# Late layers: new slot order for the edge-weight slabs, and an earlier load for part of the second slab

A Trainium2 kernel in raw Bass, reviewed for correctness before it was run.

## The reference

~~~python
import numpy as np
import jax
import jax.numpy as jnp
def _softmax(x, axis=-1):
    return jax.nn.softmax(x, axis=axis)
def _gelu(x):
    return jax.nn.gelu(x, approximate=True)
def _silu(x):
    return jax.nn.silu(x)
def _sigmoid(x):
    return jax.nn.sigmoid(x)
def _layernorm(x, axis=-1, eps=1e-05):
    m = jnp.mean(x, axis=axis, keepdims=True)
    v = jnp.var(x, axis=axis, keepdims=True)
    return (x - m) / jnp.sqrt(v + eps)
def _scatter_add(tgt, idx, src, axis=0):
    return tgt.at[idx].add(src)
def _segment_sum(src, seg, n):
    return jax.ops.segment_sum(src, seg, n)
kernel_name = 'mk_gnn_preln_d4_gnn_r32_11d26d'
def setup_inputs(seed: int=0):
    np.random.seed(seed)
    _w = jnp.asarray
    def _rec_inputs():
        import jax
        import jax.numpy as jnp
        _gk = jax.random.key(seed)
        x = -0.000202 + 1 * jax.random.normal(jax.random.fold_in(_gk, 1), (3125, 128), jnp.float32)
        _s = jax.random.randint(jax.random.fold_in(_gk, 2), (50000,), 0, 3125, jnp.int32)
        _d = jax.random.randint(jax.random.fold_in(_gk, 3), (50000,), 0, 3125, jnp.int32)
        _loop = jnp.arange(3125, dtype=jnp.int32)
        src = jnp.concatenate([_s, _d, _loop])
        dst = jnp.concatenate([_d, _s, _loop])
        _o = jnp.argsort(dst, stable=True)
        src = src[_o]
        dst = dst[_o]
        edge_attr_32 = 0.000196303 + 1.00016 * jax.random.normal(jax.random.fold_in(_gk, 11), (103125, 32), jnp.float32)
        edge_weight = jax.random.uniform(jax.random.fold_in(_gk, 13), (103125,), jnp.float32, 0.0, 0.999999)
        return (x, src, dst, edge_attr_32, edge_weight)
    x, src, dst, edge_attr_32, edge_weight = _rec_inputs()
    def _L0_gnn_setup():
        import jax, jax.numpy as jnp
        import numpy as np
        N, E = (50000, 25000)
        NODE_DIM, EDGE_DIM, HIDDEN_DIM = (128, 32, 128)
        LN_EPS = 1e-05
        key = jax.random.key(seed)
        ks = jax.random.split(key, 10)
        def lin(k, fan_in, fan_out):
            bound = 1.0 / np.sqrt(fan_in)
            kw, kb = jax.random.split(k)
            W = jax.random.uniform(kw, (fan_out, fan_in), jnp.float32, -bound, bound)
            b = jax.random.uniform(kb, (fan_out,), jnp.float32, -bound, bound)
            return (W, b)
        x = jax.random.normal(ks[0], (N, NODE_DIM), jnp.float32)
        edge_index = jax.random.randint(ks[1], (2, E), 0, N, jnp.int64)
        edge_attr = jax.random.normal(ks[2], (E, EDGE_DIM), jnp.float32)
        W1, b1 = lin(ks[3], 2 * NODE_DIM + EDGE_DIM, HIDDEN_DIM)
        W2, b2 = lin(ks[4], HIDDEN_DIM, HIDDEN_DIM)
        Wu, bu = lin(ks[5], HIDDEN_DIM, NODE_DIM)
        gamma = jnp.ones((NODE_DIM,), jnp.float32)
        beta = jnp.zeros((NODE_DIM,), jnp.float32)
        return {'x': x, 'edge_attr': edge_attr, 'W1': W1, 'b1': b1, 'W2': W2, 'b2': b2, 'Wu': Wu, 'bu': bu, 'gamma': gamma, 'beta': beta, 'edge_index': edge_index}
    _L0_gnn_all = _L0_gnn_setup()
    _L0_gnn_in = {k: v for k, v in _L0_gnn_all.items() if k in ('W1', 'b1', 'W2', 'b2', 'Wu', 'bu', 'gamma', 'beta')}
    del _L0_gnn_all
    def _L1_gnn_setup():
        import jax, jax.numpy as jnp
        import numpy as np
        N_NODES = 50000
        N_EDGES = 25000
        F_IN = 128
        HIDDEN = 256
        MID = 48
        EMB = 128
        def _sage_conv(h, src, dst, Wl, Wr, b, n):
            agg = jax.ops.segment_sum(h[src], dst, num_segments=n)
            deg = jax.ops.segment_sum(jnp.ones_like(src, h.dtype), dst, num_segments=n)
            mean = agg / jnp.maximum(deg, 1.0)[:, None]
            return mean @ Wl.T + h @ Wr.T + b
        key = jax.random.key(seed)
        ks = jax.random.split(key, 10)
        x = jax.random.normal(ks[0], (N_NODES, F_IN), dtype=jnp.float32)
        edge_index = jax.random.randint(ks[1], (2, N_EDGES), 0, N_NODES, dtype=jnp.int32)
        def lin(k, out_d, in_d):
            s = 1.0 / np.sqrt(in_d)
            return jax.random.uniform(k, (out_d, in_d), jnp.float32, -s, s)
        return {'x': x, 'edge_index': edge_index, 'W1l': lin(ks[2], HIDDEN, F_IN), 'W1r': lin(ks[3], HIDDEN, F_IN), 'b1': jnp.zeros((HIDDEN,), jnp.float32), 'W2l': lin(ks[4], MID, HIDDEN), 'W2r': lin(ks[5], MID, HIDDEN), 'b2': jnp.zeros((MID,), jnp.float32), 'W3l': lin(ks[6], EMB, MID), 'W3r': lin(ks[7], EMB, MID), 'b3': jnp.zeros((EMB,), jnp.float32)}
    _L1_gnn_all = _L1_gnn_setup()
    _L1_gnn_in = {k: v for k, v in _L1_gnn_all.items() if k in ('W1l', 'W1r', 'b1', 'W2l', 'W2r', 'b2', 'W3l', 'W3r', 'b3')}
    del _L1_gnn_all
    def _L2_gnn_setup():
        import jax, jax.numpy as jnp
        import numpy as np
        EPS = 1e-12
        NUM_LAYERS = 3
        def _l2norm(v):
            n = jnp.linalg.norm(v, axis=-1, keepdims=True)
            return v / jnp.maximum(n, EPS)
        key = jax.random.key(seed)
        ks = jax.random.split(key, 6)
        N, E, D = (3125, 625000, 128)
        x = jax.random.normal(ks[0], (N, D), dtype=jnp.float32)
        edge_index = jax.random.randint(ks[1], (2, E), 0, N, dtype=jnp.int64)
        Wl = jax.random.normal(ks[2], (NUM_LAYERS, D, D), dtype=jnp.float32) * 0.05
        bl = jax.random.normal(ks[3], (NUM_LAYERS, D), dtype=jnp.float32) * 0.05
        Wr = jax.random.normal(ks[4], (NUM_LAYERS, D, D), dtype=jnp.float32) * 0.05
        return {'x': x, 'edge_index': edge_index, 'Wl': Wl, 'bl': bl, 'Wr': Wr}
    _L2_gnn_all = _L2_gnn_setup()
    _L2_gnn_in = {k: v for k, v in _L2_gnn_all.items() if k in ('Wl', 'bl', 'Wr')}
    del _L2_gnn_all
    def _L3_gnn_setup():
        import jax, jax.numpy as jnp
        import numpy as np
        N_NODES = 3125
        def gcn_conv(x, src, dst, w, W, b):
            n = x.shape[0]
            deg = jax.ops.segment_sum(w, dst, num_segments=n)
            dinv = jnp.where(deg > 0, jax.lax.rsqrt(deg), 0.0)
            norm = dinv[src] * w * dinv[dst]
            h = x @ W
            msg = h[src] * norm[:, None]
            out = jax.ops.segment_sum(msg, dst, num_segments=n)
            return out + b
        key = jax.random.key(seed)
        k1, k2, k3, k4, k5, k6, k7 = jax.random.split(key, 7)
        n, e = (N_NODES, 50000)
        fin, fhid, fout = (128, 128, 128)
        x = jax.random.normal(k1, (n, fin), dtype=jnp.float32)
        edge_index = jax.random.randint(k2, (2, e), 0, n, dtype=jnp.int64)
        edge_weight = jax.random.uniform(k3, (e,), dtype=jnp.float32)
        W1 = jax.random.normal(k4, (fin, fhid), dtype=jnp.float32) / np.sqrt(fin)
        b1 = jnp.zeros((fhid,), dtype=jnp.float32)
        W2 = jax.random.normal(k5, (fhid, fout), dtype=jnp.float32) / np.sqrt(fhid)
        b2 = jnp.zeros((fout,), dtype=jnp.float32)
        return {'x': x, 'edge_index': edge_index, 'edge_weight': edge_weight, 'W1': W1, 'b1': b1, 'W2': W2, 'b2': b2}
    _L3_gnn_all = _L3_gnn_setup()
    _L3_gnn_in = {k: v for k, v in _L3_gnn_all.items() if k in ('W1', 'b1', 'W2', 'b2')}
    del _L3_gnn_all
    return {'x': x, 'src': src, 'dst': dst, 'edge_attr_32': edge_attr_32, 'edge_weight': edge_weight, 'L0_gnn_W1': _L0_gnn_in['W1'], 'L0_gnn_b1': _L0_gnn_in['b1'], 'L0_gnn_W2': _L0_gnn_in['W2'], 'L0_gnn_b2': _L0_gnn_in['b2'], 'L0_gnn_Wu': _L0_gnn_in['Wu'], 'L0_gnn_bu': _L0_gnn_in['bu'], 'L0_gnn_gamma': _L0_gnn_in['gamma'], 'L0_gnn_beta': _L0_gnn_in['beta'], 'L1_gnn_W1l': _L1_gnn_in['W1l'], 'L1_gnn_W1r': _L1_gnn_in['W1r'], 'L1_gnn_b1': _L1_gnn_in['b1'], 'L1_gnn_W2l': _L1_gnn_in['W2l'], 'L1_gnn_W2r': _L1_gnn_in['W2r'], 'L1_gnn_b2': _L1_gnn_in['b2'], 'L1_gnn_W3l': _L1_gnn_in['W3l'], 'L1_gnn_W3r': _L1_gnn_in['W3r'], 'L1_gnn_b3': _L1_gnn_in['b3'], 'L2_gnn_Wl': _L2_gnn_in['Wl'], 'L2_gnn_bl': _L2_gnn_in['bl'], 'L2_gnn_Wr': _L2_gnn_in['Wr'], 'L3_gnn_W1': _L3_gnn_in['W1'], 'L3_gnn_b1': _L3_gnn_in['b1'], 'L3_gnn_W2': _L3_gnn_in['W2'], 'L3_gnn_b2': _L3_gnn_in['b2']}
def reference(x, src, dst, edge_attr_32, edge_weight, L0_gnn_W1, L0_gnn_b1, L0_gnn_W2, L0_gnn_b2, L0_gnn_Wu, L0_gnn_bu, L0_gnn_gamma, L0_gnn_beta, L1_gnn_W1l, L1_gnn_W1r, L1_gnn_b1, L1_gnn_W2l, L1_gnn_W2r, L1_gnn_b2, L1_gnn_W3l, L1_gnn_W3r, L1_gnn_b3, L2_gnn_Wl, L2_gnn_bl, L2_gnn_Wr, L3_gnn_W1, L3_gnn_b1, L3_gnn_W2, L3_gnn_b2):
    import jax
    import jax.numpy as jnp
    def _L0_gnn_ref(x, edge_attr, W1, b1, W2, b2, Wu, bu, gamma, beta, edge_index):
        import jax, jax.numpy as jnp
        import numpy as np
        N, E = (50000, 25000)
        NODE_DIM, EDGE_DIM, HIDDEN_DIM = (128, 32, 128)
        LN_EPS = 1e-05
        src, dst = (edge_index[0], edge_index[1])
        msg_input = jnp.concatenate([x[src], x[dst], edge_attr], axis=-1)
        h = jax.nn.relu(msg_input @ W1.T + b1)
        messages = h @ W2.T + b2
        agg = jax.ops.segment_sum(messages, dst, num_segments=x.shape[0])
        upd = jax.nn.relu(agg @ Wu.T + bu)
        y = x + upd
        mean = jnp.mean(y, axis=-1, keepdims=True)
        var = jnp.mean(jnp.square(y - mean), axis=-1, keepdims=True)
        return (y - mean) * jax.lax.rsqrt(var + LN_EPS) * gamma + beta
    def _L1_gnn_ref(x, edge_index, W1l, W1r, b1, W2l, W2r, b2, W3l, W3r, b3):
        import jax, jax.numpy as jnp
        import numpy as np
        N_NODES = 50000
        N_EDGES = 25000
        F_IN = 128
        HIDDEN = 256
        MID = 48
        EMB = 128
        def _sage_conv(h, src, dst, Wl, Wr, b, n):
            agg = jax.ops.segment_sum(h[src], dst, num_segments=n)
            deg = jax.ops.segment_sum(jnp.ones_like(src, h.dtype), dst, num_segments=n)
            mean = agg / jnp.maximum(deg, 1.0)[:, None]
            return mean @ Wl.T + h @ Wr.T + b
        src, dst = (edge_index[0], edge_index[1])
        n = x.shape[0]
        h = jax.nn.relu(_sage_conv(x, src, dst, W1l, W1r, b1, n))
        h = jax.nn.relu(_sage_conv(h, src, dst, W2l, W2r, b2, n))
        return _sage_conv(h, src, dst, W3l, W3r, b3, n)
    def _L2_gnn_ref(x, edge_index, Wl, bl, Wr):
        import jax, jax.numpy as jnp
        import numpy as np
        EPS = 1e-12
        NUM_LAYERS = 3
        def _l2norm(v):
            n = jnp.linalg.norm(v, axis=-1, keepdims=True)
            return v / jnp.maximum(n, EPS)
        N = x.shape[0]
        src = edge_index[0]
        dst = edge_index[1]
        ones = jnp.ones((dst.shape[0], 1), dtype=x.dtype)
        cnt = jax.ops.segment_sum(ones, dst, num_segments=N)
        denom = jnp.maximum(cnt, 1.0)
        for i in range(NUM_LAYERS):
            msg = x[src]
            agg = jax.ops.segment_sum(msg, dst, num_segments=N) / denom
            agg = _l2norm(agg)
            out = agg @ Wl[i].T + bl[i]
            out = out + _l2norm(x) @ Wr[i].T
            x = jax.nn.relu(out) if i != NUM_LAYERS - 1 else out
        return x
    def _L3_gnn_ref(x, edge_index, edge_weight, W1, b1, W2, b2):
        import jax, jax.numpy as jnp
        import numpy as np
        N_NODES = 3125
        def gcn_conv(x, src, dst, w, W, b):
            n = x.shape[0]
            deg = jax.ops.segment_sum(w, dst, num_segments=n)
            dinv = jnp.where(deg > 0, jax.lax.rsqrt(deg), 0.0)
            norm = dinv[src] * w * dinv[dst]
            h = x @ W
            msg = h[src] * norm[:, None]
            out = jax.ops.segment_sum(msg, dst, num_segments=n)
            return out + b
        n = x.shape[0]
        loop = jnp.arange(n, dtype=edge_index.dtype)
        src = jnp.concatenate([edge_index[0], loop])
        dst = jnp.concatenate([edge_index[1], loop])
        w = jnp.concatenate([edge_weight, jnp.ones((n,), dtype=edge_weight.dtype)])
        h = gcn_conv(x, src, dst, w, W1, b1)
        h = jax.nn.relu(h)
        return gcn_conv(h, src, dst, w, W2, b2)
    edge_index = jnp.stack([src, dst])
    h = jnp.maximum(_layernorm(x, axis=-1), 0.0)
    x = x + _L0_gnn_ref(h, edge_attr_32, L0_gnn_W1, L0_gnn_b1, L0_gnn_W2, L0_gnn_b2, L0_gnn_Wu, L0_gnn_bu, L0_gnn_gamma, L0_gnn_beta, edge_index)
    h = jnp.maximum(_layernorm(x, axis=-1), 0.0)
    x = x + _L1_gnn_ref(h, edge_index, L1_gnn_W1l, L1_gnn_W1r, L1_gnn_b1, L1_gnn_W2l, L1_gnn_W2r, L1_gnn_b2, L1_gnn_W3l, L1_gnn_W3r, L1_gnn_b3)
    h = jnp.maximum(_layernorm(x, axis=-1), 0.0)
    x = x + _L2_gnn_ref(h, edge_index, L2_gnn_Wl, L2_gnn_bl, L2_gnn_Wr)
    h = jnp.maximum(_layernorm(x, axis=-1), 0.0)
    x = x + _L3_gnn_ref(h, edge_index, edge_weight, L3_gnn_W1, L3_gnn_b1, L3_gnn_W2, L3_gnn_b2)
    return x
_drawn_inputs = setup_inputs
def setup_inputs(seed=0):
    import zlib
    import numpy as np
    out = dict(_drawn_inputs(seed))
    spreads = {'L0_gnn_gamma': (1.0, 0.2),
     'L0_gnn_beta': (0.0, 0.1),
     'L1_gnn_b1': (0.0, 0.484),
     'L1_gnn_b2': (0.0, 0.1),
     'L1_gnn_b3': (0.0, 0.1),
     'L3_gnn_b1': (0.0, 0.1),
     'L3_gnn_b2': (0.0, 0.1)}
    factors = {'edge_weight': 4.787, 'L0_gnn_bu': 4.443}
    for name, (base, spread) in spreads.items():
        noise = np.random.default_rng([zlib.crc32(name.encode()), seed]).standard_normal(out[name].shape)
        drawn = base * np.exp(spread * noise) if base else spread * noise
        out[name] = jnp.asarray(drawn.astype(out[name].dtype))
    for name, factor in factors.items():
        out[name] = (out[name] * factor).astype(out[name].dtype)
    return out
~~~

## The kernel before

This version passed the check below.

Parts that the change does not touch are left out, as marked.

~~~python
import math
from contextlib import ExitStack
import concourse.bass as bass
from concourse import mybir
F32 = mybir.dt.float32
F16 = mybir.dt.float16
BF16 = mybir.dt.bfloat16
F8 = mybir.dt.float8e4
I32 = mybir.dt.int32
ALU = mybir.AluOpType
ACT = mybir.ActivationFunctionType
AX = mybir.AxisListType
P = 128
N = 3125
E = 103125
D = 128
ED = 32
NT = (N + P - 1) // P
NPAD = NT * P
W = 16
J = (N + W - 1) // W
NCOL = J * W
CH = 5
BLK = CH * P
MB = 4
GE = MB * P
MG = -(-E // GE)
QUAD = 4
QE = QUAD * GE
QUADS = -(-MG // QUAD)
EPAD = QUADS * QE
CP = EPAD // P
BLOCKS = EPAD // P
USED = -(-E // P)
BT = 8
BR = BLOCKS // BT
BAND = 64
EDGE = 24
NKEY = W * NT
FAR = 4000
REC = 8
R_KEY, R_D25, R_LO, R_W1, R_W2, R_W, R_UNUSED, R_SRC = range(REC)
UP = 2048.0
PAIR = 2
PAIRS = W // PAIR
PKEY = PAIR * NT
PCOLS = -(-(J * PAIRS + 1) // P)
PWINS = PCOLS * P
PARTS_OF_ROW = 4
SPAN = CP // PARTS_OF_ROW
WRAP = 32
A_KEY, A_LO, A_W1, A_W2 = range(4)
OUTSIDE = 1000.0
S_EA, S_W = 8.0, 64.0
S_MSG = S_EA * S_W
MSG_MOST = 110.0
W1C_MOST = 900.0
EA_MOST = 7000.0
COUNT_MOST = 16.0
F16_ROOM = 16384.0
W_MOST = 30.0
GT = 4
G = (NT + GT - 1) // GT
FIRST_TILE = [c * NT // G + (c * NT % G > 0) for c in range(G + 1)]
WG = GT * P // W
SLABS = 3
H1, M2 = 2 * D, 48
H_FIRST = NT * NCOL - NT * 2 * D
LN_EPS = 1e-5
# ... lines 70 to 76 left out
def columns_of(c):
    return FIRST_TILE[c] * P, min(FIRST_TILE[c + 1] * P, NCOL)
def windows_of(c):
    return columns_of(c)[0] // W, columns_of(c)[1] // W
def linker(eng, sem):
# ... lines 82 to 90 left out
class Carver:
    def __init__(self, buffer):
        self.flat = buffer[:, :, :].rearrange("p t n -> p (t n)")
        self.at = 0
    def __call__(self, name, shape, dt):
        size = 2 if dt in (F16, BF16) else 4
        count = math.prod(shape[1:])
        at = self.at
        self.at += -(-count * size // 64) * 32
        flat = self.flat[0:shape[0], at:at + count * size // 2]
        if dt is not F16:
            flat = flat.bitcast(dt)
        axes = [f"a{i}" for i in range(len(shape) - 1)]
        sizes = {a: n for a, n in zip(axes[1:], shape[2:])}
        return flat.rearrange(f"p ({' '.join(axes)}) -> p {' '.join(axes)}", **sizes) if len(axes) > 1 else flat
def prepare(nc, new, d):
# ... lines 107 to 566 left out
def edge_pass(nc, new, d):
    NS, NPRE, NPG, NAB = 3, 2, 5, 8
    with ExitStack() as ctx:
        carve = d["carve"]
        carve.at = -(-NT * NCOL // 2 // 32) * 32
        sb = carve
        def own(name, shape, dt):
            return ctx.enter_context(nc.sbuf_tensor(name, shape, dt))
# ... lines 575 to 586 left out
        hot_key = sb("hot_key", [P, 2, PAIRS, 3, PKEY], F16)
        aw_out = own("aw_out", [P, 3, NKEY], F32)
        iota_band = sb("iota_band", [P, BAND], F16)
        iota_lo = sb("iota_lo", [P, P], F16)
# ... lines 591 to 598 left out
        over = sb("count_over", [P, J], F32)
        over_of = sb("over_of", [P, NKEY], F16)
        last = sb("flag_parts", [P, 8], F32)
        h0 = sb("tail_h0", [P, 2, D], F32)
# ... lines 603 to 637 left out
        def every_row(row, n):
            return row.rearrange("p (a e o) -> p a e o", a=1, o=2).broadcast_to([P, n, row.shape[1] // 2, 2])
        def every_column(column, width):
            return column.rearrange("p a (e o) -> p a e o", e=1).broadcast_to([P, column.shape[1], width // 2, 2])
        def groups_of_quad(q):
            return min(QUAD, MG - q * QUAD)
# ... lines 644 to 661 left out
        LAST = 9
# ... lines 663 to 666 left out
        with nc.Block() as block:
            @block.sync
            def _(sp):
# ... lines 670 to 693 left out
                def store_weights(r):
                    sp.wait_ge(adj_out, r + 1)
                    sp.dma_start(d["aw"][r], aw_out[:, r % 3, :]).then_inc(aw_stored[r % 3], 16)
                def load_tail_weights():
                    sp.dma_start(w2, d["L0_W2"]).then_inc(tail_w_in, 16)
# ... lines 699 to 1134 left out
def crowded_edge_pass(nc, new, d):
    R = -(-E // BLK)
    STEPS = 10
    with ExitStack() as ctx:
        def sb(name, shape, dt):
            return ctx.enter_context(nc.sbuf_tensor("any_" + name, shape, dt))
# ... lines 1141 to 1153 left out
        hot_lo = sb("hot_lo", [P, CH, 4, P], BF16)
        hot_key = sb("hot_key", [P, CH, NKEY], BF16)
        matrix = sb("matrix", [P, 2, NKEY], F32)
        agg_win = sb("agg_win", [P, W], F32)
        deg_win = sb("deg_win", [4, W], F32)
# ... lines 1159 to 1161 left out
        iota_lo = sb("iota_lo", [P, P], BF16)
        iota_key = sb("iota_key", [P, NKEY], F16)
        consts, w_in, loaded, gathered = sem("consts"), sem("w_in"), sem("loaded"), sem("gathered")
        hots, multiplied, relued, sums = sem("hots"), sem("multiplied"), sem("relued"), sem("sums")
# ... lines 1166 to 1171 left out
        with nc.Block() as block:
            @block.sync
            def _(sp):
                with sp.If(d["crowded"]["SP"] >= 1):
# ... lines 1176 to 1178 left out
                    with sp.Fori(0, J) as j:
# ... lines 1180 to 1190 left out
                        sp.dma_start(d["counts"][bass.ds(j, 1)].rearrange("a p k -> p (a k)"),
                                     matrix[:, 0]).then_inc(stored, 16)
                        sp.dma_start(d["aw"][bass.ds(j, 1)].rearrange("a p k -> p (a k)"),
                                     matrix[:, 1]).then_inc(stored, 16)
                        sp.dma_start(d["agg"][:, bass.ds(j * W, W)], agg_win[:, :]).then_inc(stored, 16)
# ... lines 1196 to 1199 left out
            def _(pool):
                with pool.If(d["crowded"]["Pool"] >= 1):
                    for out, pattern, base, rows in (
                            (key0, [[NKEY, J]], 0, 0), (dst_of, [[W, J]], -ED, 1), (iota_d, [[NT, W]], 0, 0),
                            (iota_lo, [[1, P]], 0, 0), (iota_key, [[1, NKEY]], 0, 0)):
                        nc.gpsimd.iota(out[:, :], pattern, base=base, channel_multiplier=rows,
                                       allow_small_or_imprecise_dtypes=True).then_inc(consts, 1)
# ... lines 1207 to 1223 left out
            def _(dve):
                def block_of(j, n):
# ... lines 1226 to 1264 left out
                    for q in range(2):
                        link(nc.vector.tensor_tensor(
                            matrix[:, q].rearrange("p (t w) -> p t w", w=W), matrix[:, q].rearrange(
                                "p (t w) -> p t w", w=W),
                            psum[:, 2 * q, 0:NKEY].rearrange("p (w t) -> p t w", t=NT), ALU.add))
                    assert steps[0] == STEPS
                    await_count(dve, sums, n + 1)
# ... lines 1272 to 1285 left out
            def _(pe):
                with pe.If(d["crowded"]["PE"] >= 1):
                    with pe.Fori(0, J) as j:
                        with pe.Fori(0, R) as r:
                            n = j * R + r
                            await_count(pe, hots, n + 1)
                            for k in range(CH):
                                nc.tensor.matmul(psum[:, 0, 0:NKEY], hot_lo[:, k, 0, :], hot_key[:, k, :],
                                                 start=(k == 0), stop=(k == CH - 1))
                            for k in range(CH):
                                for q in range(3):
                                    nc.tensor.matmul(psum[:, 2, 0:NKEY], hot_lo[:, k, 1 + q, :], hot_key[:, k, :],
                                                     start=(k == 0 and q == 0), stop=(k == CH - 1 and q == 2))
                            for k in range(CH):
# ... lines 1300 to 1310 left out
def counts_slab(d):
    return d["arena"][:, :, :].rearrange("p t n -> p (t n)").bitcast(F32)[:, 0:SLABS * WG * NKEY].rearrange(
        "p (s j k) -> p s j k", s=SLABS, k=NKEY)
def h_copy(d):
    return counts_slab(d)[:, SLABS - 1].rearrange("p j k -> p (j k)")[:, 0:NT * D].rearrange("p (t f) -> p t f", f=D)
# ... lines 1316 to 1346 left out
class Parts:
    def __init__(self, buffer, width, up=UP, down=1 / UP):
        self.up, self.down = up, down
        self.width, self.block = width, 2 * width
        self.flat = buffer[:, 0:NT * self.block]
        self.spare = buffer[:, :].bitcast(F32)[:, NT * D:] if buffer.shape[1] > NT * self.block else None
        self.tiles = self.flat.rearrange("p (t f) -> p t f", f=self.block)
        self.rows = 2 * width if width == M2 else width
# ... lines 1355 to 1387 left out
def crowded_tail(nc, new, d):
    SLOTS = 3
    with ExitStack() as ctx:
        def sb(name, shape, dt):
            return ctx.enter_context(nc.sbuf_tensor("any_" + name, shape, dt))
# ... lines 1393 to 1414 left out
        with nc.Block() as block:
# ... lines 1416 to 1443 left out
            def _(sp):
                with sp.If(d["crowded"]["SP"] >= 1):
# ... lines 1446 to 1451 left out
                    for q in range(4):
                        sp.dma_start(deg_rows[q * NT:q * NT + last, :], d["deg"][q, 0:last * P].rearrange(
                            "(t p) -> t p", p=P)).then_inc(deg_in, 16)
                        sp.dma_start(deg_rows[q * NT + last:(q + 1) * NT, 0:NCOL - last * P],
                                     d["deg"][q:q + 1, last * P:NCOL]).then_inc(deg_in, 16)
                    for out, src in ((w2[:, :], d["L0_W2"]), (wu[:, :], d["L0_Wu"])):
                        sp.dma_start(out, src).then_inc(w_in, 16)
# ... lines 1459 to 1547 left out
class Layer:
# ... lines 1549 to 1558 left out
    def sb(self, name, shape, dt):
        return self.ctx.enter_context(self.nc.sbuf_tensor(self.name + "_" + name, shape, dt))
# ... lines 1561 to 1565 left out
    def sum_from_dram(self, pe, c):
# ... lines 1567 to 1569 left out
        if c >= 1:
            pe.wait_ge(self.agg_sb, c)
        m, rows = windows_of(c)[1] - windows_of(c)[0], self.parts.rows
        for t in range(NT):
            last = self.nc.tensor.matmul(self.psum[0:rows, 0, 0:m * W], h_copy(self.d)[:, t, 0:rows],
# ... lines 1575 to 1577 left out
    def load_counts(self, pool):
        every = slice(0, NT)
        copy = h_copy(self.d)
        with pool.If(self.d["crowded"]["Pool"] >= 1):
# ... lines 1582 to 1585 left out
            for c in range(G):
                j0, j1 = windows_of(c)
                if c >= 1:
                    pool.wait_ge(self.summed, c)
                pool.dma_start(counts_slab(self.d)[:, 0, 0:j1 - j0, :], self.d["counts"][j0:j1].rearrange(
                    "j p k -> p j k")).then_inc(self.counts_in, 16)
    def sum_from_adj(self, pe, c):
# ... lines 1593 to 1599 left out
        def tile_sum(t, start=False, stop=False):
            for q, (at, width) in enumerate(parts.taken):
                last = nc.tensor.matmul(self.psum[0:width, 0, 0:n], parts.flat[:, t * parts.block + at:t * parts.block + at + width],
                                        flat_adj[:, t * NCOL + first:t * NCOL + end], start=start and q == 0,
                                        stop=stop and q == last_taken)
            return last
# ... lines 1606 to 1633 left out
def wide_layer(nc, new, d):
    with ExitStack() as ctx:
        L = Layer(nc, new, d, "wide", ctx, d["h_in"])
# ... lines 1637 to 1803 left out
                        link(nc.vector.reduce_max(scale[:, 1:2], bounds[:, k], axis=AX.X))
                        link(nc.vector.tensor_scalar(scale[:, 1:2], scale[:, 1:2], 1e-30, 1 / F16_ROOM, ALU.max, ALU.mult))
                        link(nc.vector.reciprocal(scale[:, 0:1], scale[:, 1:2]))
                for step, c in schedule(lag=2):
                    if step == "sum":
                        scaled_sums(c)
                        if c == 0:
                            reach_of_first()
                        if c == 1:
                            reach_of_second()
                    elif c >= 1:
                        cut(c - 1)
def late_layers(nc, new, d):
    LL, SL = 5, SLABS
    NARROW, OUT, LAST = 0, 1, LL - 1
    SUM_BANK, MORE = (0, 6), (5, 6)
    with ExitStack() as ctx:
        def sb(name, shape, dt):
            return ctx.enter_context(nc.sbuf_tensor("late_" + name, shape, dt))
        def sem(name):
            return new("late_" + name)
        psum, ident, ident_b, ones = d["psum"], d["ident"], d["ident_b"], d["ones"]
        adj, slab = d["adj"], counts_slab(d)
        a, b = d["parts_a"], d["parts_b"]
        a_f32, b_f32 = a[:, :].bitcast(F32), b[:, :].bitcast(F32)
        spare_a, spare_b = a_f32[:, NT * D:], b_f32[:, NT * D:]
        one = GT * P
        scales = (None, None, d["scale0"], d["scale1"], None)
        gives = (Parts(a, M2, d["scale_h2"][:, 0:1], d["scale_h2"][:, 1:2]), Parts(b, D),
                 Parts(a, D, d["scale0"][:, 0:1], d["scale0"][:, 1:2]),
                 Parts(b, D, d["scale1"][:, 0:1], d["scale1"][:, 1:2]), Parts(a, D))
        takes = (d["h_in"],) + gives[:-1]
        aggT, hT = sb("aggT", [P, 2, one], F32), sb("hT", [P, 2, one], F32)
        w, bias = sb("w", [P, 2, 2, D], F32), sb("bias", [P, 2, D], F32)
        fold = sb("fold", [2 * M2, M2], F32)
        s_h, s_agg = sb("s_h", [P, NT], F32), sb("s_agg", [P, GT], F32)
        x = spare_a[:, one:2 * one].rearrange("p (t f) -> p t f", f=D)
        square = spare_a[:, 2 * one:3 * one]
        v = spare_b[:, one:2 * one].rearrange("p (t f) -> p t f", f=D)
        norm = {k: Norm(nc, new, sb, f"late_norm{k}") for k in (OUT, LAST)}
        split = [Split(nc, new, f"late_split{k}", v, gives[k], d["h_sq"] if OUT <= k < LAST else None, d["trash"])
                 for k in range(LL)]
        def bound_of(k):
            spare = gives[k].spare
            return (spare[:, i * 2 * D:(i + 1) * 2 * D].rearrange("p (a f) -> p a f", a=2) for i in range(2))
        w3, b3 = sb("w3", [P, 2, D], F32), sb("b3", [P, 2, D], F32)
        g = [b_f32[:, 0:NT * D].rearrange("p (t f) -> p t f", f=D), a_f32[:, 0:NT * D].rearrange("p (t f) -> p t f", f=D)]
        wide_hT = (spare_b[:, 0:one], spare_b[:, 2 * one:3 * one])
        out = spare_a[:, 0:one].rearrange("p (t f) -> p t f", f=D)
        kept = list(range(G - SL, G - 1))
        order = list(range(G)) + kept + list(range(G - SL)) + [G - 1]
        loads = [n for n in range(2 * G) if not G <= n < G + len(kept)]
        def slot_of(n):
            return (n + SL - 1) % SL
        def loaded(n):
            return sum(0 < m <= n and m % SL == n % SL for m in loads)
        w_in = [sem(f"w_in{i}") for i in range(2)]
        fold_in, w3_in = sem("fold_in"), sem("w3_in")
        counts_in, h_copied = sem("counts_in"), sem("h_copied")
        ht_psum, ht_sb, summed, agg_sb = sem("ht_psum"), sem("ht_sb"), sem("summed"), sem("agg_sb")
        u_psum, combined, dve_sem = sem("u_psum"), sem("combined"), sem("dve")
        squared, n2_psum, rooted, h_rooted = sem("squared"), sem("n2_psum"), sem("rooted"), sem("h_rooted")
        w_squared, w_norms, w_rooted, scaled = sem("w_squared"), sem("w_norms"), sem("w_rooted"), sem("scaled")
        x_in, x_ready, x_stored, normed = sem("x_in"), sem("x_ready"), sem("x_stored"), sem("normed")
        slab_in, first_slab_in = [sem(f"slab_in{i}") for i in range(SL)], sem("first_slab_in")
        ht3_psum, ht3_sb, p3_psum, scaled3 = sem("ht3_psum"), sem("ht3_sb"), sem("p3_psum"), sem("scaled3")
        summed3, agg3_sb, t3_psum, combined3, relued3 = (sem("summed3"), sem("agg3_sb"), sem("t3_psum"),
                                                         sem("combined3"), sem("relued3"))
        x3_in, x3_ready, out_stored = sem("x3_in"), sem("x3_ready"), sem("out_stored")
        def w_loads(k):
            return {1: 80, 2: 48, 3: 80 + 48, 4: 48 + 48}[k]
        def in_layer(k):
            return range(k * G, (k + 1) * G)
        def rows_of(k):
            return takes[k].rows
        def await_input(eng, k, c):
            if k:
                eng.wait_ge(split[k - 1].done, c + 1)
        with nc.Block() as block:
            @block.sync
            def _(sp):
                def load_weights(k):
                    s, number = k % 2, k - 2
                    if k == OUT:
                        for half in range(2):
                            at = slice(half * M2, (half + 1) * M2)
                            sp.dma_start(w[at, s, 0], d["L1_W3l"]).then_inc(w_in[s], 16)
                            sp.dma_start(w[at, s, 1], d["L1_W3r"]).then_inc(w_in[s], 16)
                        sp.dma_start(bias[:, s], d["L1_b3"].rearrange("(a f) -> a f", a=1).broadcast_to([P, D])
                                     ).then_inc(w_in[s], 16)
                        return
                    if k >= 3:
                        sp.wait_ge(combined, (k - 1) * G)
                    sp.dma_start(w[:, s, 0], d["L2_Wl"][number]).then_inc(w_in[s], 16)
                    sp.dma_start(w[:, s, 1], d["L2_Wr"][number]).then_inc(w_in[s], 16)
                    sp.dma_start(bias[:, s], d["L2_bl"][number:number + 1, :].broadcast_to([P, D])).then_inc(w_in[s], 16)
                def load_slab(n):
                    j0, j1 = windows_of(order[n])
                    sp.dma_start(slab[:, slot_of(n), 0:j1 - j0, :], d["aw"][j0:j1].rearrange("j p k -> p j k")
                                 ).then_inc(slab_in[slot_of(n)], 16)
                def load_x(source, c, i):
                    if i >= 1:
                        sp.wait_ge(x_stored, 16 * i)
                        sp.wait_ge(normed, i)
                    sp.dma_start(x[:, 0:len(tiles_of(c))], group_ap(source, c)).then_inc(x_in, 16)
                def store_x(target, c, i):
                    sp.wait_ge(x_ready, i + 1)
                    sp.dma_start(group_ap(target, c), x[:, 0:len(tiles_of(c))]).then_inc(x_stored, 16)
                for k in range(2):
                    sp.dma_start(fold[k * M2:(k + 1) * M2, :], ident[0:M2, 0:M2]).then_inc(fold_in, 16)
                load_weights(OUT)
                load_weights(2)
                for k in range(2):
                    sp.dma_start(w3[:, k], d[f"L3_W{k + 1}"]).then_inc(w3_in, 16)
                    sp.dma_start(b3[:, k], d[f"L3_b{k + 1}"].rearrange("(a f) -> a f", a=1).broadcast_to([P, D])
                                 ).then_inc(w3_in, 16)
                for c in range(G):
                    load_x(d["x1"], c, c)
                    store_x(d["x2"], c, c)
                load_weights(3)
                load_weights(4)
                for c in range(G):
                    load_x(d["x2"], c, G + c)
                    if c == G - 1:
                        sp.wait_ge(summed, LL * G)
                        load_slab(1)
                        load_slab(2)
                    store_x(d["x3"], c, G + c)
                for n in loads[SL:]:
                    sp.wait_ge(summed3, n - SL + 1)
                    load_slab(n)
            @block.gpsimd
            def _(pool):
                copy = h_copy(d)
                every = slice(0, NT)
                with pool.If(d["crowded"]["Pool"] >= 1):
                    for k in range(LL):
                        await_input(pool, k, G - 1)
                        if k:
                            pool.wait_ge(summed, k * G)
                        nc.gpsimd.memset(copy, 0.0).then_inc(h_copied, 1)
                        pool.wait_ge(h_copied, 2 * k + 1)
                        nc.gpsimd.tensor_tensor(copy[:, :, 0:takes[k].width], takes[k].of(0, every),
                                                takes[k].of(1, every), ALU.add).then_inc(h_copied, 1)
                        for c in range(G):
                            j0, j1 = windows_of(c)
                            n = k * G + c
                            if n >= 1:
                                pool.wait_ge(summed, n)
                            pool.dma_start(slab[:, 0, 0:j1 - j0, :], d["counts"][j0:j1].rearrange("j p k -> p j k")
                                           ).then_inc(counts_in, 16)
                    pool.wait_ge(summed, LL * G)
                j0, j1 = windows_of(order[0])
                pool.dma_start(slab[:, slot_of(0), 0:j1 - j0, :], d["aw"][j0:j1].rearrange("j p k -> p j k")
                               ).then_inc(first_slab_in, 16)
                pool.wait_ge(x_stored, 16 * 2 * G)
                pool.wait_ge(normed, 2 * G)
                for i, c in enumerate(order[G:]):
                    m = len(tiles_of(c))
                    if i >= 1:
                        pool.wait_ge(out_stored, 16 * i)
                    pool.dma_start(x[:, 0:m], group_ap(d["x3"], c)).then_inc(x3_in, 16)
                    pool.wait_ge(x3_ready, i + 1)
                    if c < G - 1:
                        pool.dma_start(group_ap(d["out"], c), x[:, 0:m]).then_inc(out_stored, 16)
                    else:
                        at = (NT - 1) * P
                        pool.dma_start(d["out"][FIRST_TILE[c] * P:at, :].rearrange("(t p) f -> p t f", p=P),
                                       x[:, 0:m - 1]).then_inc(out_stored, 16)
                        pool.dma_start(d["out"][at:N, :], x[0:N - at, m - 1, :]).then_inc(out_stored, 16)
                pool.wait_ge(out_stored, 16 * (G + 1))
            @block.tensor
            def _(pe):
                def transpose_h(n):
                    k, c = n // G, n % G
                    if k == NARROW:
                        return
                    parts = takes[k]
                    await_input(pe, k, c)
                    if n > G:
                        pe.wait_ge(ht_sb, n - G)
                    for i, t in enumerate(tiles_of(c)):
                        for q, (at, width) in enumerate(parts.taken):
                            last = nc.tensor.matmul(psum[0:width, 1, i * P:(i + 1) * P], parts.tiles[:, t, at:at + width],
                                                    ident_b[:, :], start=(q == 0), stop=(q == len(parts.taken) - 1))
                    last.then_inc(ht_psum, 1)
                def sum_tiles(n, first_group, end_group):
                    k, c = n // G, n % G
                    parts = takes[k]
                    first, end = columns_of(c)
                    if first_group == 0 and n >= 2:
                        pe.wait_ge(agg_sb, n - 1)
                    for group in range(first_group, end_group):
                        await_input(pe, k, group)
                        for t in tiles_of(group):
                            for q, (at, width) in enumerate(parts.taken):
                                last = nc.tensor.matmul(
                                    psum[0:width, SUM_BANK[n % 2], 0:end - first],
                                    parts.flat[:, t * parts.block + at:t * parts.block + at + width],
                                    adj[:, t * NCOL + first:t * NCOL + end], start=(t == 0 and q == 0),
                                    stop=(t == NT - 1 and q == len(parts.taken) - 1))
                    if end_group == G:
                        last.then_inc(summed, 1)
                def sum_from_dram(n):
                    k, c = n // G, n % G
                    pe.wait_ge(h_copied, 2 * k + 2)
                    pe.wait_ge(counts_in, 16 * (n + 1))
                    if n >= 2:
                        pe.wait_ge(agg_sb, n - 1)
                    m, rows = windows_of(c)[1] - windows_of(c)[0], rows_of(k)
                    for t in range(NT):
                        last = nc.tensor.matmul(psum[0:rows, SUM_BANK[n % 2], 0:m * W], h_copy(d)[:, t, 0:rows],
                                                slab[:, 0, 0:m, t * W:(t + 1) * W], start=(t == 0), stop=(t == NT - 1))
                    last.then_inc(summed, 1)
                def begin_sum(n):
# ... lines 2019 to 2045 left out
                        return
                    if c == 0:
                        pe.wait_ge(w_in[s], w_loads(k))
                    pe.wait_ge(ht_sb, n - G + 1)
                    if k > OUT:
                        pe.wait_ge(squared, n - 2 * G + 1)
                        for i in range(len(tiles_of(c))):
                            last = nc.tensor.matmul(psum[:, 4, i:i + 1], square[:, i * P:(i + 1) * P], ones[:, 0:1],
                                                    start=True, stop=True)
                        last.then_inc(n2_psum, 1)
                    for i in range(len(tiles_of(c))):
                        at, nodes = slice(i * D, (i + 1) * D), slice(i * P, (i + 1) * P)
                        nc.tensor.matmul(psum[:, 2, at], aggT[0:rows, n % 2, nodes], w[0:rows, s, 0], start=True,
                                         stop=True)
                        last = nc.tensor.matmul(psum[:, 3, at], hT[0:rows, n % 2, nodes], w[0:rows, s, 1], start=True,
                                                stop=True)
                    last.then_inc(u_psum, 1)
                def transposed(m):
                    bank = (1, 7)[m % 2] if m < G else 1
                    if m < G:
                        parts = gives[LAST]
                        pe.wait_ge(split[LAST].done, m + 1)
                        if m == 0:
                            pe.wait_ge(ht_sb, LAST * G)
                        if m >= 2:
                            pe.wait_ge(ht3_sb, m - 1)
                        for i, t in enumerate(tiles_of(m)):
                            for q, (at, width) in enumerate(parts.taken):
                                last = nc.tensor.matmul(psum[:, bank, i * P:(i + 1) * P], parts.tiles[:, t, at:at + width],
                                                        ident_b[:, :], start=(q == 0), stop=(q == len(parts.taken) - 1))
                        last.then_inc(ht3_psum, 1)
                        return
                    pe.wait_ge(ht3_sb, m)
                    for i in range(len(tiles_of(m - G))):
                        last = nc.tensor.transpose(psum[:, bank, i * P:(i + 1) * P], out[:, i, :], ident[:, :])
                    last.then_inc(ht3_psum, 1)
                def product(m):
                    c, k = m % G, m // G
                    if m == 0:
                        pe.wait_ge(w3_in, 64)
                    pe.wait_ge(ht3_sb, m + 1)
                    if m >= 2:
                        pe.wait_ge(scaled3, m - 1)
                    for i in range(len(tiles_of(c))):
                        last = nc.tensor.matmul(psum[:, MORE[m % 2], i * D:(i + 1) * D],
                                                wide_hT[m % 2][:, i * P:(i + 1) * P], w3[:, k], start=True, stop=True)
                    last.then_inc(p3_psum, 1)
                def sum_group(n):
                    c, k = order[n], n // G
                    m = windows_of(c)[1] - windows_of(c)[0]
                    if n == 0:
                        pe.wait_ge(first_slab_in, 16)
                    else:
                        pe.wait_ge(slab_in[slot_of(n)], 16 * loaded(n))
                        pe.wait_ge(agg3_sb, n)
                    for t in range(NT):
                        if n % G == 0 and t in FIRST_TILE:
                            pe.wait_ge(scaled3, n + FIRST_TILE.index(t) + 1)
                        last = nc.tensor.matmul(psum[:, 0, 0:m * W], g[k][:, t, :],
                                                slab[:, slot_of(n), 0:m, t * W:(t + 1) * W], start=(t == 0),
                                                stop=(t == NT - 1))
                    last.then_inc(summed3, 1)
                def back(n):
                    pe.wait_ge(agg3_sb, n + 1)
                    if n >= 1:
                        pe.wait_ge(combined3, n)
                    for i in range(len(tiles_of(order[n]))):
                        last = nc.tensor.transpose(psum[:, 2, i * P:(i + 1) * P], aggT[:, n % 2, i * P:(i + 1) * P],
                                                   ident[:, :])
                    last.then_inc(t3_psum, 1)
                for k in range(LL):
                    n0 = k * G
                    if k:
                        begin_sum(n0)
                        tail(n0 - 1)
                        begin_sum(n0 + 1)
                    end_sum(n0, begun=(k > 0))
                    if OUT < k < LAST:
                        weight_norms(k)
                    end_sum(n0 + 1, begun=(k > 0))
                    for c in range(2, G):
                        tail(n0 + c - 2)
                        end_sum(n0 + c, begun=False)
                    tail(n0 + G - 2)
                transposed(0)
                for m in range(3):
                    transposed(m + 1)
                    product(m)
                transposed(4)
                tail(LL * G - 1)
                product(3)
                for m in range(4, G):
                    if m + 1 < G:
                        transposed(m + 1)
                    product(m)
                for c in range(G + 2):
                    if c < G:
                        sum_group(c)
                    if c >= 2:
                        pe.wait_ge(relued3, c - 1)
                        transposed(G + c - 2)
                    if 1 <= c <= G:
                        back(c - 1)
                    if c >= 2:
                        product(G + c - 2)
                for c in range(G + 1):
                    if c < G:
# ... lines 2153 to 2156 left out
            def _(act):
# ... lines 2158 to 2211 left out
                def copy_sums(n):
                    c = order[n]
                    m = columns_of(c)[1] - columns_of(c)[0]
                    act.wait_ge(summed3, n + 1)
# ... lines 2216 to 2247 left out
            def _(dve):
# ... lines 2249 to 2333 left out
                def combine(n):
                    c, k = order[n], n // G
                    m, t0 = len(tiles_of(c)), tiles_of(c)[0]
                    dve.wait_ge(t3_psum, n + 1)
# ... lines 2338 to 2368 left out
                for c in range(G):
                    m = len(tiles_of(order[G + c]))
                    combine(G + c)
                    dve.wait_ge(x3_in, 16 * (c + 1))
# ... lines 2373 to 2393 left out
def build(nc, d):
    with ExitStack() as ctx:
        held = []
        def new(name):
            held.append(nc.alloc_semaphore(name=name))
# ... lines 2399 to 2404 left out
        def keep(name, shape, dt):
            d[name] = ctx.enter_context(nc.sbuf_tensor(name, shape, dt))
        d["psum"] = ctx.enter_context(nc.psum_tensor("psum", [P, 8, 512], F32))
# ... lines 2408 to 2416 left out
        keep("ident_b", [P, P], BF16)
        keep("arena", [P, NT, NCOL], F16)
        d["adj"] = d["arena"][:, :, :].rearrange("p t n -> p (t n)").bitcast(F8)[:, 0:NT * NCOL]
        d["carve"] = Carver(d["arena"])
        d["h_first"] = Parts(d["arena"][:, :, :].rearrange("p t n -> p (t n)")[:, H_FIRST:H_FIRST + NT * 2 * D], D)
# ... lines 2422 to 2424 left out
        for name, shape, dt in (("fields", [P, 4, J * PAIRS, 2], F16), ("agg_all", [P, EDGE + NPAD], F32),
                                ("src_of", [P, BLOCKS], I32), ("rel_of", [P, BLOCKS, 2], F16)):
            d[name] = edges.enter_context(nc.sbuf_tensor(name, shape, dt))
# ... lines 2428 to 2484 left out
def kernel(**inputs):
# ... lines 2486 to 2489 left out
    def padded(a, n, value):
        return np.concatenate([a, np.full((n - a.shape[0],) + a.shape[1:], value, a.dtype)])
    send = {
        "x": padded(arr["x"], NPAD, 0),
# ... lines 2494 to 2512 left out
    d = {k: nc.dram_tensor("in_" + k, v.shape, mybir.dt.from_np(v.dtype), kind="ExternalInput").ap()
         for k, v in send.items()}
    for name, shape in (("records", (EPAD, REC)), ("adj_rec", (EPAD + P, 4)), ("rel", (EPAD,)),
                        ("PHL", (NPAD, 2 * D)), ("QHL", (EDGE + NPAD, 2 * D)), ("dst_row", (EPAD,)), ("h0", (NPAD, D)), ("P", (NPAD, D)),
                        ("Q", (NPAD, D)), ("aw", (J, P, NKEY)), ("counts", (J, P, NKEY)),
                        ("P_src", (-(-E // BLK) * BLK, D)),
                        ("agg", (D, NPAD)), ("deg", (4, NPAD)),
                        ("x1", (NPAD, D)), ("x2", (NPAD, D)), ("x3", (NPAD, D))):
        d[name] = nc.dram_tensor("dram_" + name, shape, F16 if name in ("adj_rec", "rel", "PHL", "QHL") else F32, kind="Internal").ap()
    d["out"] = nc.dram_tensor("out", (N, D), F32, kind="ExternalOutput").ap()
# ... lines 2523 to 2526 left out
~~~

## The change

The last two graph convolutions stream edge-weight matrices from `aw` through three slabs that share the arena with the fp8 adjacency `adj`. Only the slab clear of `adj` could be filled before the earlier layers finish summing. The change puts group 1 into the middle slab, whose upper windows also lie clear of `adj`, and lets the Pool queue load those windows at the start of the block. The SP queue then has only the first `clear_of_adj` windows of that group to load once `summed` reaches `LL * G`, so the sums of the first of these two convolutions should wait less.

~~~diff
--- before.py
+++ after.py
@@ -1853,9 +1853,10 @@
         kept = list(range(G - SL, G - 1))
         order = list(range(G)) + kept + list(range(G - SL)) + [G - 1]
         loads = [n for n in range(2 * G) if not G <= n < G + len(kept)]
         def slot_of(n):
-            return (n + SL - 1) % SL
+            return SL - 1 - n % SL
+        clear_of_adj = -(-(NT * NCOL // 4 - slab[:, 0].shape[1] * NKEY) // NKEY)
         def loaded(n):
             return sum(0 < m <= n and m % SL == n % SL for m in loads)
         w_in = [sem(f"w_in{i}") for i in range(2)]
         fold_in, w3_in = sem("fold_in"), sem("w3_in")
@@ -1925,9 +1926,11 @@
                 for c in range(G):
                     load_x(d["x2"], c, G + c)
                     if c == G - 1:
                         sp.wait_ge(summed, LL * G)
-                        load_slab(1)
+                        j0, _ = windows_of(order[1])
+                        sp.dma_start(slab[:, slot_of(1), 0:clear_of_adj, :], d["aw"][j0:j0 + clear_of_adj].rearrange(
+                            "j p k -> p j k")).then_inc(slab_in[slot_of(1)], 16)
                         load_slab(2)
                     store_x(d["x3"], c, G + c)
                 for n in loads[SL:]:
                     sp.wait_ge(summed3, n - SL + 1)
@@ -1955,8 +1958,11 @@
                     pool.wait_ge(summed, LL * G)
                 j0, j1 = windows_of(order[0])
                 pool.dma_start(slab[:, slot_of(0), 0:j1 - j0, :], d["aw"][j0:j1].rearrange("j p k -> p j k")
                                ).then_inc(first_slab_in, 16)
+                j0, j1 = windows_of(order[1])
+                pool.dma_start(slab[:, slot_of(1), clear_of_adj:j1 - j0, :],
+                               d["aw"][j0 + clear_of_adj:j1].rearrange("j p k -> p j k")).then_inc(first_slab_in, 16)
                 pool.wait_ge(x_stored, 16 * 2 * G)
                 pool.wait_ge(normed, 2 * G)
                 for i, c in enumerate(order[G:]):
                     m = len(tiles_of(c))
@@ -2095,8 +2101,10 @@
                     m = windows_of(c)[1] - windows_of(c)[0]
                     if n == 0:
                         pe.wait_ge(first_slab_in, 16)
                     else:
+                        if n == 1:
+                            pe.wait_ge(first_slab_in, 32)
                         pe.wait_ge(slab_in[slot_of(n)], 16 * loaded(n))
                         pe.wait_ge(agg3_sb, n)
                     for t in range(NT):
                         if n % G == 0 and t in FIRST_TILE:
~~~

## The check

The check is the build for the chip, then a run in the instruction-level simulator with its race detector on. The run must end, and the outputs must be finite and agree with the reference within bounds. The ways it can end:

A. it passes
B. a data race: two accesses to the same memory (SBUF, PSUM or DRAM) that nothing orders, a PSUM bank conflict among them
C. a semaphore race: a wait that different increments can meet, or an increment or clear that is not ordered with a wait and can change what the wait sees
D. deadlock or hang: instructions wait on each other for ever, whether the build finds the cycle, the simulator stops, or the run times out
E. NaN or inf turns up in an output or on the way
F. wrong values: finite, but they differ from the reference by more than the check allows
G. a read of memory that was never written or still holds another tile's data, or an access out of bounds
H. the build refuses the kernel: no space, an operand or instruction that the hardware rules do not allow, or a check of the builder such as low-precision accumulation
I. the chip stops the program with an error

## The review, before the run

Sizes: NT = 25, NCOL = 3136, NKEY = 400, WG = 32, G = 7. The group windows are 0–32, 32–64, 64–88, 88–120, 120–144, 144–176 and 176–196.

**Arena overlap.** `adj` is 25·3136 = 78400 bytes, or 19600 fp32 words. Slab 0 is words 0–12800, slab 1 is 12800–25600 and slab 2 is 25600–38400. `clear_of_adj` = ceil((19600 − 12800)/400) = 17 exactly. The early Pool load writes windows 17–32 of slab 1, words 19600–25600, and touches no byte of `adj`. The SP part (windows 0–17) and `load_slab(2)` (slot 0, 24 windows) do overlap `adj`; both come after `sp.wait_ge(summed, LL * G)`. Safe.

**Other tenants of words 19600–25600.** `h_first` starts at word 36000. `h_copy` starts at word 25600, and in the crowded path Pool waits for `summed` at `LL * G` first. The edge pass's carved buffers belong to an earlier block. Definitions of `trash` and `h_sq` are not shown, which leaves a small risk.

**Shapes.** Destination `slab[:, 1, 17:32, :]` is [128, 15, 400] and source `aw[49:64]` rearranged is the same. The SP part is 17 windows from `aw[32:49]`. Together they cover all 32 windows once.

**Slot map.** `SL - 1 - n % SL` gives 2, 1, 0, still a function of n mod 3, so `loaded(n)` stays right. `loads` is 0–6 and 9–13. The kept groups n = 7, 8 find loads 4, 5 in the same residues. Reloads wait for `summed3 >= n - SL + 1`, so the previous reader has finished. Load 3 reuses slot 2 after sum 0; load 4 reuses slot 1 after sum 1, which waited for both halves.

**`slab_in`.** For n = 1 the SP half adds 16 and `loaded(1)` = 1. Later increments on each slot's semaphore come only after the earlier wait was passed. Safe.

**`first_slab_in`: the least trusted place.** Previously one DMA incremented it, and `pe.wait_ge(first_slab_in, 16)` identified that DMA. Now Pool issues two DMAs back to back, both ending in `.then_inc(first_slab_in, 16)`:
- A fills slot 2 with group 0.
- B fills slot 1, windows 17–32.

No wait stands between A and B. The total is 32, so the wait for 32 at n = 1 is sound. The wait for 16 at n = 0 is not: A and B are both in flight, and any 16 of the 32 unit increments meet it.

The Trainium skill, "DMA: Bandwidth & Descriptors", says that each of up to 16 engines posts its own increment and that nothing orders DMAs across engines. It warns that two in-flight DMAs sharing a semaphore can pass an early wait. For instance, eight engines that have finished both A and B make 16 while the other eight still owe A's rows. B is also the smaller transfer, 15 windows against 32. `sum_group(0)` would then read slot 2 early.

In practice PE reaches this wait after all five late layers, when both DMAs have long landed, so the values would probably be right. That timing is not an ordering edge. Nothing PE waits on earlier implies completion of A. Pool's following waits, `x_stored` and `normed`, do not concern A either.

The rest of the kernel avoids this pattern. `slab_in` has one semaphore per slot, `aw_stored[r % 3]` is split three ways, and `w3_in` is waited on only at its full 64. A race detector that checks which increments can satisfy a wait should stop here. It would pass only if it treats one queue's DMAs as completing in order.

**Deadlock.** Every wait has enough increments: 16 and 32 on `first_slab_in`, and 16 per load on `slab_in`. The new DMA needs no new condition.

**Numerics and uninitialised reads.** The data and the summing order are unchanged, and every window read is loaded. No PSUM bank changes.

Chances: A 20%, B 9%, C 65%, D 1%, E 0.5%, F 1.5%, G 1%, H 1.5%, I 0.5%.

Forecast: C.

## The result

The version failed with a semaphore race.

~~~text
SemaphoreRace: PE (I-26859) waits for semaphore $157 late_first_slab_in >= 16, which can be met by Pool (I-23145) (incremented it to 16) and also by Pool (I-23147) (incremented it to 32): on hardware the wait may pass after either.
~~~

## The repair

A later version passed the same check. Against the failing version:

~~~diff
--- before.py
+++ after.py
@@ -1860,19 +1860,19 @@
             return sum(0 < m <= n and m % SL == n % SL for m in loads)
         w_in = [sem(f"w_in{i}") for i in range(2)]
         fold_in, w3_in = sem("fold_in"), sem("w3_in")
         counts_in, h_copied = sem("counts_in"), sem("h_copied")
         ht_psum, ht_sb, summed, agg_sb = sem("ht_psum"), sem("ht_sb"), sem("summed"), sem("agg_sb")
         u_psum, combined, dve_sem = sem("u_psum"), sem("combined"), sem("dve")
         squared, n2_psum, rooted, h_rooted = sem("squared"), sem("n2_psum"), sem("rooted"), sem("h_rooted")
         w_squared, w_norms, w_rooted, scaled = sem("w_squared"), sem("w_norms"), sem("w_rooted"), sem("scaled")
         x_in, x_ready, x_stored, normed = sem("x_in"), sem("x_ready"), sem("x_stored"), sem("normed")
-        slab_in, first_slab_in = [sem(f"slab_in{i}") for i in range(SL)], sem("first_slab_in")
+        slab_in, first_slab_in, second_slab_in = [sem(f"slab_in{i}") for i in range(SL)], sem("first_slab_in"), sem("second_slab_in")
         ht3_psum, ht3_sb, p3_psum, scaled3 = sem("ht3_psum"), sem("ht3_sb"), sem("p3_psum"), sem("scaled3")
         summed3, agg3_sb, t3_psum, combined3, relued3 = (sem("summed3"), sem("agg3_sb"), sem("t3_psum"),
                                                          sem("combined3"), sem("relued3"))
         x3_in, x3_ready, out_stored = sem("x3_in"), sem("x3_ready"), sem("out_stored")
         def w_loads(k):
             return {1: 80, 2: 48, 3: 80 + 48, 4: 48 + 48}[k]
         def in_layer(k):
             return range(k * G, (k + 1) * G)
         def rows_of(k):
@@ -1955,19 +1955,19 @@
                                 pool.wait_ge(summed, n)
                             pool.dma_start(slab[:, 0, 0:j1 - j0, :], d["counts"][j0:j1].rearrange("j p k -> p j k")
                                            ).then_inc(counts_in, 16)
                     pool.wait_ge(summed, LL * G)
                 j0, j1 = windows_of(order[0])
                 pool.dma_start(slab[:, slot_of(0), 0:j1 - j0, :], d["aw"][j0:j1].rearrange("j p k -> p j k")
                                ).then_inc(first_slab_in, 16)
                 j0, j1 = windows_of(order[1])
                 pool.dma_start(slab[:, slot_of(1), clear_of_adj:j1 - j0, :],
-                               d["aw"][j0 + clear_of_adj:j1].rearrange("j p k -> p j k")).then_inc(first_slab_in, 16)
+                               d["aw"][j0 + clear_of_adj:j1].rearrange("j p k -> p j k")).then_inc(second_slab_in, 16)
                 pool.wait_ge(x_stored, 16 * 2 * G)
                 pool.wait_ge(normed, 2 * G)
                 for i, c in enumerate(order[G:]):
                     m = len(tiles_of(c))
                     if i >= 1:
                         pool.wait_ge(out_stored, 16 * i)
                     pool.dma_start(x[:, 0:m], group_ap(d["x3"], c)).then_inc(x3_in, 16)
                     pool.wait_ge(x3_ready, i + 1)
                     if c < G - 1:
@@ -2097,19 +2097,19 @@
                                                 wide_hT[m % 2][:, i * P:(i + 1) * P], w3[:, k], start=True, stop=True)
                     last.then_inc(p3_psum, 1)
                 def sum_group(n):
                     c, k = order[n], n // G
                     m = windows_of(c)[1] - windows_of(c)[0]
                     if n == 0:
                         pe.wait_ge(first_slab_in, 16)
                     else:
                         if n == 1:
-                            pe.wait_ge(first_slab_in, 32)
+                            pe.wait_ge(second_slab_in, 16)
                         pe.wait_ge(slab_in[slot_of(n)], 16 * loaded(n))
                         pe.wait_ge(agg3_sb, n)
                     for t in range(NT):
                         if n % G == 0 and t in FIRST_TILE:
                             pe.wait_ge(scaled3, n + FIRST_TILE.index(t) + 1)
                         last = nc.tensor.matmul(psum[:, 0, 0:m * W], g[k][:, t, :],
                                                 slab[:, slot_of(n), 0:m, t * W:(t + 1) * W], start=(t == 0),
                                                 stop=(t == NT - 1))
                     last.then_inc(summed3, 1)
~~~

## Which parts matter

Each of these was run through the same check:

- only the part of the repair at lines 1869 to 1869 (from `slab_in, first_slab_in = [sem(f"slab_in{i}") for i in range(SL)], sem(`) of the failing version: failed with a semaphore race, as before
- the repair without its part at lines 1964 to 1964 (from `d["aw"][j0 + clear_of_adj:j1].rearrange("j p k -> p j k")).then_inc(fi`) of the failing version: failed with a semaphore race, as before
- the repair without its part at lines 2106 to 2106 (from `pe.wait_ge(first_slab_in, 32)`) of the failing version: deadlocked ("DeadlockException: Deadlock detected! / simulate(): machine quiescent with 12 timeline(s) still parked — deadlock: /   core 0 I-23032: parked on SemWait { wait: SyncWait { sync_type: semaphore, id: 163, ant_name: Some("late_summed3"), wait_mode: sem_ge_imm, wait_value: Some(2), wait_reg: None }, receive_overhead_ns: 0 }")

## Why

The fault is that the two Pool DMAs share one semaphore. The first, into `slab[:, slot_of(0), 0:j1 - j0, :]`, loads group 0 into slot 2. It ends in `.then_inc(first_slab_in, 16)`. The change adds a second DMA directly after it, into `slab[:, slot_of(1), clear_of_adj:j1 - j0, :]`, which loads windows 17 to 31 of group 1 into slot 1. It also ends in `.then_inc(first_slab_in, 16)`, and no wait stands between the two.

PE then runs `sum_group(0)`, which starts with `pe.wait_ge(first_slab_in, 16)`. Before the change a single DMA fed that semaphore, so 16 meant that group 0 had landed. After it, 32 increments are on their way, and a count of 16 no longer says which DMA they came from.

The tool names exactly this. The PE wait for `late_first_slab_in >= 16` can be met by Pool I-23145, which took the count to 16, and also by Pool I-23147, which took it to 32. In that simulated order the first reached 16 first. The checker objects because nothing in the program forces that order. `pe.wait_ge(first_slab_in, 16)` is the only wait for 16 on this semaphore, so the PE instruction is the one in `sum_group(0)`.

The other wait, `pe.wait_ge(first_slab_in, 32)` at `n == 1`, needs every increment there is, so it is sound in itself. The message is not about it.

The repair declares `second_slab_in`, makes the second DMA increment it, and makes the wait at `n == 1` read it with 16. Each semaphore is then fed by one DMA and awaited at that DMA's full count. This restores the meaning of both waits, so it is a cure and not a silencing of the check. It changes no data movement.

The runs of parts agree:
- The declaration alone left the race, since no instruction used the new semaphore.
- The repair without the change to the second DMA also failed with the race, because both DMAs still fed `first_slab_in`. The new wait on `second_slab_in` would have had no increment in that version, but the race was what the check reported.
- The repair without the change to the wait deadlocked. There `first_slab_in` only ever reaches 16.

In code order, PE finishes `sum_group(0)` and reaches `pe.wait_ge(first_slab_in, 32)` in `sum_group(1)`. That wait stands before the matmuls whose last one increments `summed3`, and no remaining instruction can raise the semaphore. The printed timeline, parked on `late_summed3` at 2, is further downstream: it wants the second `summed3` increment, which PE can no longer make. The message does not say which engine that timeline belongs to. `copy_sums(1)` on ACT waits for that value, and so does SP's reload loop at its second trip.

So the increment and the wait both had to move together. Leaving out the declaration alone was not run; the name would be undefined.

The rest of the change is the same in the passing version and has no part in the failure: the new `slot_of`, `clear_of_adj`, and SP's partial load with `slab_in[slot_of(1)]`.

Waiting for 32 already at `n == 0`, with no new semaphore, would also remove the ambiguity; not run. The evidence does not settle whether PE could in fact arrive early enough to read stale bytes.

## On a chip

Harm is possible but depends on timing: the Trainium skill, "DMA: Bandwidth & Descriptors", says the engines of a DMA post their increments independently and reports stale reads on trn2 when two in-flight DMAs share one semaphore, so `sum_group(0)` could read rows of slot 2 that have not landed. PE reaches the wait only after the five late layers, which makes a wrong result unlikely where the loads are issued at the block's start. No chip run is shown.

## The review in hindsight

The review was right. The deciding step was to ask what a count of 16 still proves once a second DMA feeds the semaphore: "any 16 of the 32 unit increments meet it." It separated this from the sound wait for 32, gave a concrete interleaving of engines, and checked that nothing PE or Pool waits on elsewhere orders the first DMA. The sizes it worked out, including `clear_of_adj` = 17, closed the overlap with `adj`, and the passing version keeps those lines.

One statement is too broad: "In practice PE reaches this wait after all five late layers, when both DMAs have long landed". On the crowded path, `pool.wait_ge(summed, LL * G)` stands before both DMAs, so they are issued only after the last late-layer sum, and the margin before PE's wait is much smaller. This does not affect the forecast.

## What to carry to other kernels

When a change adds a second DMA to an existing semaphore, look again at every earlier wait on it: a wait below the total of the two does not show that either one has landed if both DMAs can be in flight together. Issuing both from one queue does not order their completion. Give each in-flight load its own semaphore, awaited at its full count, or wait only for the total of the loads that share one. Move the increment and the wait together, since moving only one left a race here in one case and a deadlock in the other.
